# A change to a kernel

A Trainium2 kernel in raw Bass. Each change is traced through the code before it is run; then its result is given, and at the end why.

## The inputs

From the reference program:

~~~python
kernel_name = 'mk_gnn_preln_d4_gnn_r64_3d1b52'
~~~

The reference program's inputs, by name, type and shape:

~~~text
x: float32 [100000, 64]
src: int32 [50000]
dst: int32 [50000]
edge_attr_64: float32 [50000, 64]
L0_gnn_W3: float32 [128, 64]
L0_gnn_b3: float32 [128]
L0_gnn_W4: float32 [64, 128]
L0_gnn_b4: float32 [64]
L1_gnn_W: float32 [64, 64]
L1_gnn_b: float32 [64]
L1_gnn_eps: float32 []
L2_gnn_attn_w: float32 [1, 128]
L2_gnn_temp: float32 [9]
~~~

## The kernel

This version passes the check below. Parts that the changes do not touch are left out, as marked.

~~~python
_N, _E, _D = 100000, 50000, 64
def _build(nc, x, src, dst, edge_attr, W3, b3, W4, b4, W1, b1, eps, attn_w, temp, out):
    import math
    from contextlib import ExitStack
    import concourse.bass as bass
    from concourse import mybir
    f32, f16, i32 = mybir.dt.float32, mybir.dt.float16, mybir.dt.int32
    ALU = mybir.AluOpType
    ACT = mybir.ActivationFunctionType
    AXX = mybir.AxisListType.X
    ds = bass.ds
    P = 128
    N, E, D = _N, _E, _D
    HID = W3.shape[0]
    CH = 14
    NCH = 28
# ... lines 17 to 22 left out
    XC = COLS + 2
    AW = D + 3
# ... lines 25 to 41 left out
    with ctx:
        def sb(name, shape, dt=f32):
            return ctx.enter_context(nc.sbuf_tensor(name, shape, dt))
        def sem(name):
            return ctx.enter_context(nc.semaphore(name))
# ... lines 47 to 64 left out
        X = sb("X", [P, XC, D])
# ... lines 66 to 80 left out
        after = sb("after", [P, COLS])
# ... lines 82 to 123 left out
        mixb = sb("mixb", [P, K3 + 1])
        wk = sb("wk", [P, 1])
        scales = sb("scales", [P, 2, 2, CH])
        lneps = sb("lneps", [P, 1])
        zrow = sb("zrow", [1, AW])
        G = sb("G", [P, 2, CH, AW])
# ... lines 130 to 142 left out
        xm = sb("xm", [P, CH, D])
        st = sb("st", [P, CH, 6])
        lnw = sb("lnw", [P, 6, CH])
# ... lines 146 to 173 left out
        flat = X[:, :, :].rearrange("p a b -> p (a b)")
# ... lines 175 to 198 left out
        edge_slot = [spare[:, :, :], G[:, 1, :, 0:D]]
# ... lines 200 to 203 left out
        row_be = [rowsB, rowsE]
        row_d = [rowsD, G[:, 0, :, :]]
# ... lines 206 to 217 left out
        dve_step = sem("dve_step")
        pool_step = sem("pool_step")
        map_cleared = sem("map_cleared")
        map_init = sem("map_init")
        ends_ready = sem("ends_ready")
        seated = [sem("seated0"), sem("seated1")]
        map_loaded = sem("map_loaded")
        hot_ready = sem("hot_ready")
        hot_used = sem("hot_used")
        counts_made = sem("counts_made")
        look_stored = sem("look_stored")
        found_some = [sem("found_some0"), sem("found_some1")]
        found_all = sem("found_all")
        flags_ready = sem("flags_ready")
        counts_ready = sem("counts_ready")
        seats_ordered = sem("seats_ordered")
        flags_stored = sem("flags_stored")
        counts_stored = sem("counts_stored")
        counts_loaded = sem("counts_loaded")
        short_ready = sem("short_ready")
        looked = [sem("looked0"), sem("looked1")]
        look_done = sem("look_done")
        widths_ready = sem("widths_ready")
        widths_stored = sem("widths_stored")
        widths_loaded = sem("widths_loaded")
        widest_ready = sem("widest_ready")
        widest_stored = sem("widest_stored")
# ... lines 245 to 250 stand in the diff
        gathered_rest, gathered3_rest = sem("gathered_rest"), sem("gathered3_rest")
        used = [sem("used0"), sem("used1")]
        raw_ready = sem("raw_ready")
        raw_stored = [sem("raw_stored0"), sem("raw_stored1")]
        own_loaded = [sem("own_loaded0"), sem("own_loaded1")]
        attr_gathered = [sem("attr_gathered0"), sem("attr_gathered1")]
        attr_stored = [sem("attr_stored0"), sem("attr_stored1")]
        edges_gathered = [sem("edges_gathered0"), sem("edges_gathered1")]
        edges_stored = [sem("edges_stored0"), sem("edges_stored1")]
        ea_loaded = [sem("ea_loaded0"), sem("ea_loaded1")]
        x_loaded = [sem("x_loaded0"), sem("x_loaded1")]
        x_free = [sem("x_free0"), sem("x_free1")]
        out_stored = [sem("out_stored0"), sem("out_stored1")]
        rows_ready = sem("rows_ready")
        stored = {k: sem(f"stored_{k}") for k in "bcd"}
        seats_stored = {k: [sem(f"seats_{k}0"), sem(f"seats_{k}1")] for k in "ae"}
        dense_stored = {k: [sem(f"dense_{k}0"), sem(f"dense_{k}1")] for k in "abcde"}
        var_ready = sem("var_ready")
        scales_ready = sem("scales_ready")
        scaled = sem("scaled")
        sd_ready = sem("sd_ready")
        dif_ready = sem("dif_ready")
        exp_ready = sem("exp_ready")
        mixed_ready = sem("mixed_ready")
# ... lines 275 to 305 left out
        class Reached:
            def __init__(self, eng, name, start=0):
                self.eng, self.reg = eng, eng.alloc_register(name)
                eng.reg_mov(self.reg, start)
            def more(self, n):
                self.eng.reg_add(self.reg, self.reg, n)
                return self.reg
            def skip(self, n):
                self.eng.reg_add(self.reg, self.reg, n)
        FIRST = 1
        sp_waited, pool_waited, pe_waited = sem("sp_waited"), sem("pool_waited"), sem("pe_waited")
# ... lines 317 to 327 left out
        def wide(t, n=D):
            return t.unsqueeze(2).to_broadcast([t.shape[0], t.shape[1], n])
# ... lines 330 to 357 left out
        def _(sp):
            r_used = [Reached(sp, f"sp_used{s}", FIRST) for s in (0, 1)]
            r_xf = [Reached(sp, f"sp_xf{s}", FIRST) for s in (0, 1)]
# ... lines 361 to 389 left out
            def load_tiles(first, last):
                with sp.Fori(first, last) as i:
                    for s in (0, 1):
                        sp.wait_ge(x_free[s], r_xf[s].reg)
                        sp.sem_inc(sp_waited, 1)
                        r_xf[s].skip(1)
                        sp.dma_start(xin[:, s, :, :], nodes(x, (2 * i + s) * TILE)).then_inc(x_loaded[s], 16)
            load_tiles(0, NT // 2 - 1)
            for s in (0, 1):
                sp.wait_ge(x_free[s], r_xf[s].reg)
                sp.sem_inc(sp_waited, 1)
                r_xf[s].skip(1)
# ... lines 402 to 419 left out
            for s in (0, 1):
                sp.wait_ge(x_free[s], r_xf[s].reg)
                sp.sem_inc(sp_waited, 1)
                sp.wait_ge(out_stored[s], FIRST + 16 * NT // 2)
                sp.sem_inc(sp_waited, 1)
            r_fs = Reached(sp, "sp_fs")
            r_st = {k: Reached(sp, f"sp_stored_{k}", FIRST) for k in "bc"}
            r_raw = [Reached(sp, f"sp_raw{s}", FIRST) for s in (0, 1)]
            def load_staged(k, c, s):
                sp.wait_ge(raw_stored[s], r_raw[s].reg)
                sp.sem_inc(sp_waited, 1)
                r_raw[s].skip(16)
                sp.dma_start(G[:, s, :, 0:D], staged_rows(k, c)).then_inc(staged_loaded[s], 16)
            for n, k in enumerate("abc"):
# ... lines 434 to 440 left out
                if k == "a":
                    sp.wait_ge(seats_stored["a"][0], FIRST + 16 * NCH // 2)
                    sp.wait_ge(seats_stored["a"][1], FIRST + 16 * NCH // 2)
# ... lines 444 to 448 left out
                def load_own(c, s, late=False):
                    sp.wait_ge(used[s], r_used[s].reg)
                    sp.sem_inc(sp_waited, 1)
                    r_used[s].skip(1)
# ... lines 453 to 455 left out
                with sp.Fori(0, SPLIT // 2) as i:
                    for s in (0, 1):
                        load_own(2 * i + s, s)
                        r_raw[s].skip(16)
                if k == "a":
                    for m in range(K3):
# ... lines 462 to 465 left out
                        load_own(SPLIT + m, m % 2)
                        for h in (0, 1):
                            sp.wait_ge(staged_stored[h], FIRST + 16 * (m + 1))
                        sp.wait_ge(staged_ready, m + 1)
                        load_staged(k, m, m % 2)
                else:
                    sp.wait_ge(staged_ready, K3 + n)
                    with sp.Fori(0, K3 // 2) as i:
                        for s in (0, 1):
                            load_own(2 * i + (SPLIT + s), s, True)
                            load_staged(k, 2 * i + s, s)
            for s in (0, 1):
                r_used[s].skip(SPLIT // 2)
                r_raw[s].skip(16 * (SPLIT // 2))
            sp.wait_ge(staged_ready, K3 + 3)
            with sp.Fori(0, K3 // 2) as i:
                for s in (0, 1):
                    sp.wait_ge(used[s], r_used[s].reg)
                    sp.sem_inc(sp_waited, 1)
                    r_used[s].skip(1)
                    load_staged("d", 2 * i + s, s)
                    sp.dma_start(own[:, s, :, :], staged_rows("d", 2 * i + s)).then_inc(staged_loaded[s], 16)
            sp.wait_ge(step_done, K2 + 1)
            for n in range(K3):
# ... lines 490 to 495 stand in the diff
                sp.dma_start(seats(alt_e, 0, SPLIT + (n - 1) % K3), dead_rows[(n - 1) % K3]).then_inc(dead_stored, 16)
        @block.gpsimd
        def _(pool):
            r_step = Reached(pool, "pool_steps")
            r_used = [Reached(pool, f"pool_used{s}", FIRST) for s in (0, 1)]
            r_raw = [Reached(pool, f"pool_raw{s}", FIRST) for s in (0, 1)]
            r_lk = [Reached(pool, f"pool_lk{s}") for s in (0, 1)]
            r_fg = Reached(pool, "pool_fg")
            r_fr = Reached(pool, "pool_fr")
            r_fs = Reached(pool, "pool_fs")
            r_sd = Reached(pool, "pool_sd")
            zero = pool.alloc_register("pool_zero")
            bound = pool.alloc_register("pool_bound")
            pool.reg_mov(zero, 0)
            def last_row(table):
                pool.reg_add(bound, zero, table.shape[0] - 1)
            def gather(to, table, index, s):
                pool.indirect_dma_start(to, None, table, bass.IndirectOffsetOnAxis(ap=index, axis=0),
                                        bounds_check=bound, oob_is_err=False).then_inc(s, 16)
            def scatter(table, index, frm, s):
                pool.indirect_dma_start(table, bass.IndirectOffsetOnAxis(ap=index, axis=0), frm, None,
                                        bounds_check=bound, oob_is_err=False).then_inc(s, 16)
            pool.iota(placeI[:, :], pattern=[[1, COLS]], base=0, channel_multiplier=COLS).then_inc(pool_step, 1)
            pool.wait_ge(pool_step, r_step.more(1))
            pool.sem_inc(pool_waited, 1)
            pool.iota(p512[:, :], pattern=[[1, 1]], base=0, channel_multiplier=512).then_inc(pool_step, 1)
            pool.wait_ge(pool_step, r_step.more(1))
            pool.sem_inc(pool_waited, 1)
            pool.iota(iotaN, pattern=[[1, LOB]], base=0, channel_multiplier=LOB).then_inc(pool_step, 1)
            pool.wait_ge(pool_step, r_step.more(1))
            pool.sem_inc(pool_waited, 1)
            pool.iota(iota16[:, :], pattern=[[1, LOB]], base=0, channel_multiplier=0,
                      allow_small_or_imprecise_dtypes=True).then_inc(pool_step, 1)
            pool.wait_ge(pool_step, r_step.more(1))
            pool.sem_inc(pool_waited, 1)
            pool.memset(ident[:, :], 0.0).then_inc(pool_step, 1)
            pool.wait_ge(pool_step, r_step.more(1))
            pool.sem_inc(pool_waited, 1)
            pool.affine_select(out=ident[:, :], in_=ident[:, :], compare_op=ALU.not_equal, fill=1.0,
                               base=0, pattern=[[-1, P]], channel_multiplier=1).then_inc(pool_step, 1)
            pool.wait_ge(pool_step, r_step.more(1))
            pool.sem_inc(pool_waited, 1)
# ... lines 538 to 551 left out
            pool.tensor_copy(lookN[0:NHI, :, 0], smap[0:NHI, :]).then_inc(pool_step, 1)
            pool.wait_ge(pool_step, r_step.more(1))
            pool.sem_inc(pool_waited, 1)
# ... lines 555 to 574 left out
            def look_landed(s):
                pool.wait_ge(looked[s], r_lk[s].more(16 * CH))
                pool.sem_inc(pool_waited, 1)
            with pool.Fori(0, LEVELS + 1):
                pool.wait_ge(flags_ready, r_fl.more(1))
                pool.sem_inc(pool_waited, 1)
                pool.dma_start(flagtab.rearrange("(p j) f -> p (j f)", p=P), flags[:, :]).then_inc(flags_stored, 16)
                pool.wait_ge(counts_ready, r_cr.more(1))
                pool.sem_inc(pool_waited, 1)
                pool.dma_start(counts, cn[:, 0:1]).then_inc(counts_stored, 16)
                pool.wait_ge(counts_stored, r_cs.more(16))
                pool.sem_inc(pool_waited, 1)
                pool.dma_start(row[:, 1, 0:P], counts.rearrange("p o -> o p")).then_inc(counts_loaded, 16)
                pool.wait_ge(flags_stored, r_fls.more(16))
                pool.sem_inc(pool_waited, 1)
                pool.wait_ge(short_ready, r_sh.more(1))
                pool.sem_inc(pool_waited, 1)
# ... lines 592 to 604 left out
            def attr_rows(c):
                last_row(edge_attr)
                for h in (0, 1):
                    if c:
                        pool.wait_ge(attr_stored[h], 16 * c)
                    for j in range(h * half, h * half + half):
                        gather(G[:, 1, j, 0:D], edge_attr, eidx[:, c * CH + j:c * CH + j + 1], attr_gathered[h])
                for h in (0, 1):
                    at = c * CH + h * half
                    pool.wait_ge(attr_gathered[h], 16 * half * (c + 1))
                    pool.dma_start(attr.rearrange("(p j) f -> p j f", p=P)[:, at:at + half, :],
                                   G[:, 1, h * half:h * half + half, 0:D]).then_inc(attr_stored[h], 16)
# ... lines 617 to 621 left out
            for c in range(NCH):
                if c >= 2:
                    pool.wait_ge(x_gathered[c % 2], 16 * CH * (c // 2))
                for j in range(c * CH, c * CH + CH):
                    gather(X[:, j, :], x, dst_gat[:, j:j + 1], x_gathered[c % 2])
            gather(X[:, FC, :], x, fidx[:, F_DST:F_DST + 1], x_front)
            for c in range(HEAD, MID):
                attr_rows(c)
            for k in KINDS:
                for s in (0, 1):
                    pool.wait_ge(dense_stored[k][s], FIRST + 16 * NT // 2)
            for s in (0, 1):
                pool.wait_ge(out_stored[s], FIRST + 16 * NT // 2)
# ... lines 635 to 646 left out
            def refill(k, c):
                pool.tensor_copy(idxs[:, 0, :], idxA[:, ds(c * CH + EARLY, CH)]).then_inc(pool_step, 1)
                pool.wait_ge(pool_step, r_step.more(1))
                pool.sem_inc(pool_waited, 1)
# ... lines 651 to 654 left out
                pool.sem_inc(pool_waited, 1)
                pool.dma_start(staged_rows(k, c), spare[:, :, :]).then_inc(refilled, 16)
                pool.wait_ge(refilled, r_ref.more(16))
                pool.sem_inc(pool_waited, 1)
# ... lines 659 to 664 left out
            r_wide = [Reached(pool, f"pool_wide{h}", FIRST) for h in (0, 1)]
            def stage_rows():
                many = pool.value_load(againI[0:1, 1:2], min_val=0, max_val=1)
                for m in range(K3):
                    last_row(whole)
                    for h in (0, 1):
                        pool.wait_ge(staged_stored[h], r_wide[h].reg)
                        pool.sem_inc(pool_waited, 1)
                        r_wide[h].skip(16)
# ... lines 674 to 676 left out
                    with pool.If(many > 0):
                        for h in (0, 1):
                            pool.wait_ge(staged_stored[h], r_wide[h].reg)
                            pool.sem_inc(pool_waited, 1)
# ... lines 681 to 694 left out
            def sweep(k):
# ... lines 696 to 698 left out
                for c in range(SPLIT):
                    s = c % 2
                    pool.wait_ge(used[s], r_used[s].reg)
                    pool.sem_inc(pool_waited, 1)
                    r_used[s].skip(1)
                    pool.wait_ge(raw_stored[s], r_raw[s].reg)
                    pool.sem_inc(pool_waited, 1)
                    r_raw[s].skip(16)
                    for j in range(CH):
                        to = gathered_rest if k == "d" and s == 1 and j >= HALF_CH else gathered[s]
                        gather(G[:, s, j, 0:D], tab, idxA[:, c * CH + j:c * CH + j + 1], to)
                if k == "c":
                    last_row(edge_attr)
                    for c in range(SPLIT, NCH):
                        s = c % 2
                        pool.wait_ge(used[s], r_used[s].reg)
                        pool.sem_inc(pool_waited, 1)
                        r_used[s].skip(1)
                        for j in range(CH):
                            gather(ea[:, s, j, :], edge_attr, eidx[:, c * CH + j:c * CH + j + 1], edges_late[s])
                for s in (0, 1):
                    if k != "c":
                        r_used[s].skip(K3 // 2)
                    r_raw[s].skip(16 * (K3 // 2))
            def narrow_sweep(table, k, W, done, rest, widths=WI):
                wide_to = pool.value_load(widths[0:1, ds(k, 1)], min_val=0, max_val=COLS)
                last_row(table)
                for i in range(NCH // 2):
                    with pool.If(wide_to > i * (2 * CH)):
                        for s in (0, 1):
                            pool.wait_ge(used[s], r_used[s].reg)
                            pool.sem_inc(pool_waited, 1)
                            r_used[s].skip(1)
                            pool.wait_ge(raw_stored[s], r_raw[s].reg)
                            pool.sem_inc(pool_waited, 1)
                            r_raw[s].skip(16)
                            if i == 0 and s == 0:
                                pool.wait_ge(f_stored, r_fs.reg)
                                pool.sem_inc(pool_waited, 1)
                            for j in range(CH):
                                at = (2 * i + s) * CH + j
                                gather(G[:, s, j, 0:W], table, idxC[:, at:at + 1], rest if s == 1 and j >= HALF_CH else done[s])
            def front_sums(table, at, last, W):
                for s in (0, 1):
                    pool.wait_ge(raw_stored[s], r_raw[s].reg)
                    pool.sem_inc(pool_waited, 1)
# ... lines 745 to 747 left out
            def front_rows(table, col, frm, wait=True):
                pool.wait_ge(f_ready, r_fr.more(1))
                pool.sem_inc(pool_waited, 1)
                last_row(table)
                scatter(table, fidx[:, col:col + 1], frm, f_stored)
                r_fs.skip(16)
                if wait:
                    pool.wait_ge(f_stored, r_fs.reg)
                    pool.sem_inc(pool_waited, 1)
            r_stored = {k: Reached(pool, f"pool_stored_{k}", FIRST) for k in "bcd"}
            for s in (0, 1):
                pool.wait_ge(seats_stored["a"][s], FIRST + 16 * NCH // 2)
            pool.sem_inc(pool_waited, 1)
# ... lines 761 to 766 left out
            pool.sem_inc(pool_waited, 1)
            sweep("b")
            tail_rows(TAIL0, TAIL[0])
            front_sums(raw, F_SEAT, F_TSEAT, D)
            front_rows(tab, F_TAB_W, rowsC[:, 0, :])
            pool.wait_ge(stored["c"], r_stored["c"].more(16 * NCH))
            pool.sem_inc(pool_waited, 1)
            sweep("c")
            front_sums(raw, F_SEAT, F_TSEAT, D)
            front_rows(tab, F_TAB_W, rowsD[:, 0, 0:D])
            pool.wait_ge(stored["d"], r_stored["d"].more(16 * NCH))
            pool.sem_inc(pool_waited, 1)
            pool.wait_ge(zeros_stored, 64)
            pool.wait_ge(step_done, r_sd.more(1))
            pool.sem_inc(pool_waited, 1)
            def attention_end(to):
                front_sums(to, F_SEAT, F_TSEAT, AW)
                front_rows(to, F_SEAT_W, FR[:, 0, :], False)
                pool.wait_ge(step_done, r_sd.more(1))
                pool.sem_inc(pool_waited, 1)
            sweep("d")
            attention_end(alt_d)
            with pool.Fori(1, K2 // 2) as n:
                for table, to, k in ((alt_d, even_d, 2 * n), (even_d, alt_d, 2 * n + 1)):
                    narrow_sweep(table, k, AW, gathered, gathered_rest)
# ... lines 792 to 797 stand in the diff
            front_rows(tab, F_TAB_W, rowsE[:, 0, :])
            r_er = Reached(pool, "pool_er")
            r_es = Reached(pool, "pool_es", 16 * CH * K3)
            def early_rows(a, b):
                if a == 0:
                    pool.wait_ge(early_ready, r_er.more(1))
                    pool.sem_inc(pool_waited, 1)
                last_row(out)
                for j in range(a, b):
                    scatter(out, oidx[:, j:j + 1], rowsA[:, j, :], early_stored)
            def last_step(table, to, k):
                narrow_sweep(table, k, D, gathered3, gathered3_rest, WP)
                early_rows(0, CH - 4)
                pool.wait_ge(dead_stored, 16 * K3)
                pool.sem_inc(pool_waited, 1)
                front_sums(to, F_SEAT, F_TSEAT, D)
                early_rows(CH - 4, CH)
                front_rows(to, F_SEAT_W, FR[:, 0, 0:D], False)
                pool.wait_ge(step_done, r_sd.more(1))
                pool.sem_inc(pool_waited, 1)
            last_step(tab, alt_e, 1)
            with pool.Fori(1, K3 // 2) as n:
                last_step(alt_e, even_e, 2 * n)
                last_step(even_e, alt_e, 2 * n + 1)
            last_step(alt_e, even_e, K3)
            pool.wait_ge(final_ready, 1)
            last_row(out)
            static = range(EARLY)
            for j in static:
                scatter(out, dst_out[:, j:j + 1], X[:, j, :], final_stored)
            scatter(out, fidx[:, F_OUT:F_OUT + 1], X[:, FC, :], final_stored)
            with pool.Fori(1, K3 + 1) as k:
                again = pool.value_load(againI[0:1, ds(k, 1)], min_val=0, max_val=1)
                with pool.If(again > 0):
                    pool.tensor_copy(rowsA[:, :, :], X[:, ds(COLS - k * CH, CH), :])
                    pool.tensor_copy(idxs[:, 0, :], dst_out[:, ds(COLS - k * CH, CH)]).then_inc(pool_step, 1)
                    pool.wait_ge(pool_step, r_step.more(1))
                    pool.sem_inc(pool_waited, 1)
# ... lines 836 to 839 left out
                    pool.sem_inc(pool_waited, 1)
            pool.wait_ge(final_stored, 16 * (len(static) + 1))
        @block.scalar
        def _(act):
# ... lines 844 to 849 left out
            def root(R):
                act.wait_ge(var_ready, r_var.more(1))
                nc.scalar.activation(lnw[:, 4, 0:R], lnw[:, 3, 0:R], ACT.Sqrt, bias=lneps[:, 0:1],
# ... lines 853 to 877 left out
            def store_raw(to, s, W):
                act.wait_ge(raw_ready, r_raw.more(1))
                act.dma_start(to, G[:, s, :, 0:W]).then_inc(raw_stored[s], 16)
# ... lines 881 to 883 left out
            for s in (0, 1):
                act.sem_inc(raw_stored[s], FIRST)
                act.sem_inc(staged_stored[s], FIRST)
                act.sem_inc(out_stored[s], FIRST)
                for k in "abcde":
                    act.sem_inc(dense_stored[k][s], FIRST)
                for k in "ae":
                    act.sem_inc(seats_stored[k][s], FIRST)
            for k in "bcd":
                act.sem_inc(stored[k], FIRST)
# ... lines 894 to 904 left out
            r_be = [Reached(act, f"act_be{s}", FIRST) for s in (0, 1)]
            r_conv = Reached(act, "act_conv")
            r_cc = Reached(act, "act_cc")
            def conv_rows(s):
                act.wait_ge(dense_stored["e"][s], r_be[s].reg)
                r_be[s].skip(16)
                act.wait_ge(conv_ready, r_conv.more(1))
                nc.scalar.activation(row_be[s][:, :, :].rearrange("p a b -> p (a b)"),
# ... lines 913 to 918 left out
            def rows_b(s, first):
                conv_rows(s)
                act.dma_start(node_rows("b", first), row_be[s][:, :, :]).then_inc(dense_stored["b"][s], 16)
            def store_e(s, first):
                act.wait_ge(rows_ready, r_rows.more(1))
                act.dma_start(nodes(out, first), xout[:, s, :, :]).then_inc(out_stored[s], 16)
                act.dma_start(node_rows("e", first), row_be[s][:, :, :]).then_inc(dense_stored["e"][s], 16)
# ... lines 926 to 928 left out
            def dense_half(s, now, before, o, other):
                root(CH)
                turn_copy(CH, TR_OF[o])
                r_conv.skip(1)
                store_a(s, now)
                if before is not None:
                    store_d(s, before)
# ... lines 936 to 947 left out
            dense_half(1, TILES[1], None, 0, TILES[0])
            with act.Fori(1, NT // 2 - 1) as i:
                dense_half(0, 2 * i * TILE, (2 * i - 2) * TILE, 1, (2 * i - 1) * TILE)
                dense_half(1, (2 * i + 1) * TILE, (2 * i - 1) * TILE, 0, 2 * i * TILE)
            dense_half(0, TILES[NT - 2], TILES[NT - 4], 1, TILES[NT - 3])
            act.wait_ge(dense_stored["a"][0], FIRST + 16 * NT // 2)
            act.wait_ge(dense_stored["b"][0], FIRST + 16 * NT // 2)
            act.wait_ge(dense_stored["c"][0], FIRST + 16 * NT // 2)
            dense_half(1, TILES[NT - 1], TILES[NT - 3], 0, TILES[NT - 2])
            turn_copy(CH, TR_OF[1])
            store_d(0, TILES[NT - 2])
            root(CH)
            root(CH)
            act.wait_ge(dense_stored["e"][0], FIRST + 16 * NT // 2)
            act.wait_ge(out_stored[0], FIRST + 16 * NT // 2)
            store_e(1, TILES[NT - 1])
            act.wait_ge(dense_stored["d"][0], FIRST + 16 * NT // 2)
            store_d(1, TILES[NT - 1])
            act.wait_ge(var_ready, r_var.more(1))
            nc.scalar.activation(tmpB[:, :], tmpA[:, :], ACT.Sqrt).then_inc(sd_ready, 1)
            act.wait_ge(var_ready, r_var.more(1))
            nc.scalar.activation(tmpB[:, :], tmpA[:, :], ACT.Sqrt, bias=1.0).then_inc(sd_ready, 1)
            act.wait_ge(var_ready, r_var.more(1))
            nc.scalar.activation(tmpB[:, :], snE[:, :], ACT.Sqrt).then_inc(sd_ready, 1)
            act.wait_ge(seats_cleared, 64)
# ... lines 973 to 984 stand in the diff
                    if k == "a":
                        act.wait_ge(scaled, r_scaled.more(1))
                        act.dma_start(seat_rows(k, c), rows[s][:, :, :]).then_inc(seats_stored[k][s], 16)
                root(CH)
                with act.Fori(0, NCH // 2 - 1) as i:
                    for s in (0, 1):
                        root(CH)
                        scaled_rows(2 * i + s, s)
                root(CH)
                scaled_rows(NCH - 2, 0)
                scaled_rows(NCH - 1, 1)
                root(2)
            seat_pass("a", row_ac)
            def raw_and_hidden(c, s, before=None):
                store_raw(seats(raw, 0, c), s, D)
                if before is not None:
                    store_rows(seat_rows("b", before), rowsB[:, :, :], stored["b"])
                turn_copy(CH, TR_OF[s])
                hidden_relu(CH)
            raw_and_hidden(0, 0)
            with act.Fori(0, NCH // 2 - 1) as i:
                raw_and_hidden(2 * i + 1, 1, 2 * i)
                raw_and_hidden(2 * i + 2, 0, 2 * i + 1)
            raw_and_hidden(NCH - 1, 1, NCH - 2)
            store_rows(seat_rows("b", NCH - 1), rowsB[:, :, :], stored["b"])
# ... lines 1010 to 1068 left out
            seat_pass("e", row_be)
# ... lines 1070 to 1079 left out
        def _(pe):
# ... lines 1081 to 1162 left out
            r_rows.skip(1)
            dense_linear(1)
            with pe.Fori(0, NT // 2 - 1):
                dense_products(0)
                r_rows.skip(2)
                dense_linear(0)
                dense_products(1)
                r_rows.skip(2)
# ... lines 1171 to 1174 left out
            with pe.Fori(0, NCH // 2):
                for s in (0, 1):
                    pe.wait_ge(mixed_ready, r_mix.more(1))
                    pe.sem_inc(pe_waited, 1)
                    hidden([agg, xm][s], CH, TR_OF[s])
# ... lines 1180 to 1217 left out
        def _(dve):
# ... lines 1219 to 1223 left out
            r_stored = {k: Reached(dve, f"dve_st_{k}", FIRST) for k in "bcd"}
            r_seats = {k: [Reached(dve, f"dve_seats_{k}{s}", FIRST) for s in (0, 1)] for k in "ae"}
# ... lines 1226 to 1239 left out
            def nth():
                steps[0] += 1
                return steps[0]
            def fresh():
                dve.sem_clear(dve_step)
                steps[0] = 0
            for s in (0, 1):
                dve.sem_inc(used[s], FIRST)
                dve.sem_inc(x_free[s], FIRST)
# ... lines 1249 to 1261 left out
            for k, w in enumerate(mix):
                v.memset(mixb[:, k:k + 1], w)
# ... lines 1264 to 1268 left out
            v.memset(X[:, FC + 1:XC, :], 0.0)
# ... lines 1270 to 1370 left out
            with dve.Fori(1, NCH) as c:
                fresh()
# ... lines 1373 to 1382 left out
            def spread_of(xr, R):
                m_sum, m_dif, m2, var = (lnw[:, k, 0:R] for k in range(4))
# ... lines 1385 to 1397 left out
            def norm(xr, to, R):
                m_sum, sd, rs = (lnw[:, k, 0:R] for k in (0, 4, 5))
                spread_of(xr, R)
                for a0, a1 in (PARTS if R == CH else [(0, R)]):
                    v.scalar_tensor_tensor(xm[:, a0:a1, :], wide(m_sum[:, a0:a1]), -0.5, xr[:, a0:a1, :], ALU.mult, ALU.add)
# ... lines 1403 to 1405 left out
                v.scalar_tensor_tensor(to, xm[:, 0:R, :], 0.0, wide(rs), ALU.max, ALU.mult).then_inc(dve_step, 1)
                dve.wait_ge(dve_step, nth())
            def xcols(c):
                return X[:, ds(c * CH, CH), :]
            def dots(to, R, which=(0, 1)):
                for k in which:
                    v.tensor_tensor(xm[:, 0:R, :], to[:, :, 0:D], flat_rows(attn[:, k * D:(k + 1) * D], R),
                                    ALU.mult).then_inc(dve_step, 1)
                    dve.wait_ge(dve_step, nth())
                    v.tensor_reduce(to[:, :, D + k:D + k + 1], xm[:, 0:R, :], AXX, ALU.add).then_inc(dve_step, 1)
# ... lines 1416 to 1420 left out
            def stage_a(to, xr, dv, R, ready):
                norm(xr, to, R)
                v.tensor_tensor(to, to, wide(dv), ALU.mult).then_inc(dve_step, 1)
# ... lines 1424 to 1426 left out
            def dense_a(s):
                dve.wait_ge(x_loaded[s], r_xl[s].more(16))
                dve.wait_ge(dense_stored["c"][s], r_dc[s].reg)
                r_dc[s].skip(16)
# ... lines 1431 to 1434 left out
            def dense_c(s):
                xs = xin[:, s, :, :]
                r_conv.skip(1)
                dve.wait_ge(conv_copied, r_cc.more(1))
                v.tensor_tensor(xs, xs, row_be[s][:, :, :], ALU.add).then_inc(dve_step, 1)
# ... lines 1440 to 1443 left out
            def dense_d(s):
                xs = xin[:, s, :, :]
                after_linear(xs, CH, TR_OF[s])
                dve.wait_ge(dense_stored["d"][s], r_dd[s].reg)
                r_dd[s].skip(16)
# ... lines 1449 to 1451 left out
            def dense_e(s):
                xs = xin[:, s, :, :]
                dve.wait_ge(dense_stored["b"][s], r_db[s].more(16))
                norm(xs, row_be[s][:, :, :], CH)
                dve.wait_ge(out_stored[s], r_do[s].reg)
                r_do[s].skip(16)
                v.scalar_tensor_tensor(xout[:, s, :, :], row_be[s][:, :, :], mixb[:, 0:1], xs, ALU.mult, ALU.add).then_inc(dve_step, 1)
# ... lines 1459 to 1475 left out
            def stage_d(xr, R, ready, T=TR):
                after_linear(xr, R, T)
                dve.wait_ge(stored["d"], r_stored["d"].reg)
                if ready is rows_ready:
                    r_stored["d"].skip(16)
# ... lines 1481 to 1483 left out
            def stage_e(to, xr, R, ready):
                norm(xr, to, R)
                v.scalar_tensor_tensor(xr, to, mixb[:, 0:1], xr, ALU.mult, ALU.add).then_inc(dve_step, 1)
                dve.wait_ge(dve_step, nth())
                dve.sem_inc(ready, 1)
            r_da, r_db, r_dc, r_dd = ([Reached(dve, f"dve_dense_{k}{s}", FIRST) for s in (0, 1)] for k in "abcd")
            r_do = [Reached(dve, f"dve_dense_out{s}", FIRST) for s in (0, 1)]
# ... lines 1491 to 1498 left out
            def dense_pairs(n):
                with dve.Fori(0, n):
                    fresh()
# ... lines 1502 to 1746 left out
            for k in "abcde":
                for s in (0, 1):
                    dve.wait_ge(dense_stored[k][s], FIRST + 16 * NT // 2)
# ... lines 1750 to 1781 left out
            r_scaled = Reached(dve, "dve_scaled")
            r_x = [Reached(dve, f"dve_x{s}") for s in (0, 1)]
            def scales_of(c, s, by=None):
                sc, off = scales[:, s, 0, :], scales[:, s, 1, :]
                dve.wait_ge(sd_ready, r_sd.more(1))
                v.reciprocal(sc, lnw[:, 4, :]).then_inc(dve_step, 1)
                dve.wait_ge(dve_step, nth())
                if by is not None:
                    v.tensor_tensor(sc, sc, by, ALU.mult).then_inc(dve_step, 1)
                    dve.wait_ge(dve_step, nth())
                v.scalar_tensor_tensor(off, lnw[:, 0, :], -0.5, sc, ALU.mult, ALU.mult).then_inc(dve_step, 1)
                dve.wait_ge(dve_step, nth())
                dve.sem_inc(scales_ready, 1)
            def rows_of_a(c, s, first=False):
                dve.wait_ge(x_gathered[s], r_x[s].more(16 * CH))
                v.tensor_copy(chn[:, 0, :], dinv[:, ds(c * CH, CH)])
                spread_of(xcols(c), CH)
                if not first:
                    dve.wait_ge(scaled, r_scaled.more(1))
                scales_of(c, s, chn[:, 0, :])
            fresh()
            for s in (0, 1):
                rows_of_a(s, s, True)
            with dve.Fori(1, NCH // 2) as i:
                fresh()
                for s in (0, 1):
                    rows_of_a(2 * i + s, s)
            r_scaled.skip(2)
# ... lines 1810 to 1834 left out
            for s in (0, 1):
                dve.wait_ge(seats_stored["a"][s], FIRST + 16 * NCH // 2)
            stage_a(rowsA[:, 0:2, :], X[:, FC:XC, :], dinv[:, FC:XC], 2, f_rows)
# ... lines 1838 to 1851 left out
            def sums(s, W, go, j0, j1):
                for j in range(j0, j1):
                    before = carry[:, 0:W] if j == j0 else G[:, s, j - 1, 0:W]
                    v.scalar_tensor_tensor(G[:, s, j, 0:W], before, go[:, j:j + 1], G[:, s, j, 0:W],
                                           ALU.mult, ALU.add).then_inc(dve_step, 1)
                    dve.wait_ge(dve_step, nth())
                v.tensor_copy(carry[:, 0:W], G[:, s, j1 - 1, 0:W]).then_inc(dve_step, 1)
                dve.wait_ge(dve_step, nth())
            def chain(s, W, go, j0=0, j1=CH):
                for j in range(j0, j1):
                    before = carry[:, 0:W] if j == 0 else G[:, s, j - 1, 0:W]
                    v.scalar_tensor_tensor(G[:, s, j, 0:W], before, go[:, j:j + 1], G[:, s, j, 0:W],
                                           ALU.mult, ALU.add).then_inc(dve_step, 1)
                    dve.wait_ge(dve_step, nth())
                if j1 == CH:
                    dve.sem_inc(raw_ready, 1)
                    v.tensor_copy(carry[:, 0:W], G[:, s, CH - 1, 0:W]).then_inc(dve_step, 1)
# ... lines 1869 to 1881 left out
            def stage_b(m, o, dv, R, ready, s=None):
                v.tensor_tensor(agg[:, 0:R, :], m, o, ALU.add).then_inc(dve_step, 1)
                dve.wait_ge(dve_step, nth())
                if s is not None:
                    dve.sem_inc(used[s], 1)
                v.tensor_tensor(agg[:, 0:R, :], agg[:, 0:R, :], wide(dv), ALU.mult).then_inc(dve_step, 1)
                dve.wait_ge(dve_step, nth())
                dve.sem_inc(mixed_ready, 1)
                dve.wait_ge(stored["b"], r_stored["b"].reg)
                if s is not None:
                    r_stored["b"].skip(16)
                dve.wait_ge(conv_ready, r_conv.more(1))
                v.tensor_tensor(rowsB[:, 0:R, :], TR[:, 0:R * D].rearrange("p (a b) -> p a b", b=D),
                                wide(dv), ALU.mult).then_inc(dve_step, 1)
                dve.wait_ge(dve_step, nth())
                dve.sem_inc(ready, 1)
            mixed = [agg, xm]
# ... lines 1899 to 1903 left out
            def sums_a(c, s, late):
# ... lines 1905 to 1910 left out
                v.tensor_tensor(mixed[s][:, :, :], G[:, s, :, 0:D], own[:, s, :, :], ALU.add).then_inc(dve_step, 1)
                dve.wait_ge(dve_step, nth())
                dve.sem_inc(used[s], 1)
                v.tensor_tensor(mixed[s][:, :, :], mixed[s][:, :, :], wide(chn[:, 2 * s + 1, :]), ALU.mult).then_inc(dve_step, 1)
                dve.wait_ge(dve_step, nth())
                dve.sem_inc(mixed_ready, 1)
            def rows_of_b(s):
                dve.wait_ge(stored["b"], r_stored["b"].reg)
                r_stored["b"].skip(16)
                dve.wait_ge(conv_ready, r_conv.more(1))
                v.tensor_tensor(rowsB[:, :, :], TR_OF[s][:, 0:CH * D].rearrange("p (a b) -> p a b", b=D),
                                wide(chn[:, 2 * s + 1, :]), ALU.mult).then_inc(dve_step, 1)
# ... lines 1923 to 1926 left out
            with dve.Fori(0, SPLIT // 2 - 1) as i:
                fresh()
# ... lines 1929 to 1936 left out
            with dve.Fori(SPLIT // 2, NCH // 2 - 1) as i:
                fresh()
# ... lines 1939 to 1951 left out
            def stage_c(m, o, dv, xr, R, ready, s=None):
                v.tensor_tensor(agg[:, 0:R, :], m, o, ALU.add).then_inc(dve_step, 1)
                dve.wait_ge(dve_step, nth())
                if s is not None:
                    dve.sem_inc(used[s], 1)
                parts = PARTS if R == CH else [(0, R)]
                for a0, a1 in parts:
                    end = v.tensor_tensor(agg[:, a0:a1, :], agg[:, a0:a1, :], wide(dv[:, a0:a1]), ALU.mult)
# ... lines 1960 to 1969 left out
                dve.wait_ge(stored["c"], r_stored["c"].reg)
                if s is not None:
                    r_stored["c"].skip(16)
# ... lines 1973 to 1975 left out
            for first, last, late in ((0, SPLIT, False), (SPLIT, NCH, True)):
                with dve.Fori(first // 2, last // 2) as i:
                    fresh()
                    for s in (0, 1):
# ... lines 1980 to 1986 left out
                        stage_c(G[:, s, :, 0:D], own[:, s, :, :], chn[:, 1, :], xcols(c), CH,
# ... lines 1988 to 1990 left out
            stage_c(FR[:, :, 0:D], fown[:, :, :], dinv[:, FC:XC], X[:, FC:XC, :], 2, f_ready)
# ... lines 1992 to 1995 left out
            def sums_c(c, s, late):
                g = G[:, s, :, 0:D]
# ... lines 1998 to 2015 left out
            def rows_of_d(c, s):
                stage_d(xcols(c), CH, rows_ready, TR_OF[s])
# ... lines 2018 to 2021 left out
            with dve.Fori(0, SPLIT // 2 - 1) as i:
                fresh()
# ... lines 2024 to 2031 left out
            with dve.Fori(SPLIT // 2, NCH // 2 - 1) as i:
                fresh()
# ... lines 2034 to 2046 left out
            stage_d(X[:, FC:XC, :], 2, f_ready)
# ... lines 2048 to 2081 left out
            def step_d(k, first=False):
# ... lines 2083 to 2088 left out
                def attention_chunk(c, s, late=False):
                    g = G[:, s, :, :]
# ... lines 2091 to 2102 left out
                def attention_piece(c, s, j0, j1, parts, late):
                    n = j1 - j0
                    g = G[:, s, :, :]
# ... lines 2106 to 2146 left out
                    for a0, a1 in parts:
                        end = v.tensor_tensor(g[:, a0:a1, :], g[:, a0:a1, :], wide(p_all[:, a0:a1], AW), ALU.mult)
# ... lines 2149 to 2156 left out
                    for a0, a1 in parts:
                        end = v.tensor_tensor(agg[:, a0:a1, :], g[:, a0:a1, 0:D], wide(rw_all[:, a0:a1]), ALU.mult)
# ... lines 2159 to 2162 left out
                    for a0, a1 in parts:
                        part = X[:, ds(c * CH + a0, a1 - a0), :]
                        end = v.tensor_tensor(part, part, agg[:, a0:a1, :], ALU.add)
                    end.then_inc(dve_step, 1)
                    dve.wait_ge(dve_step, nth())
                if first:
                    for start, stop, late in ((0, SPLIT, False), (SPLIT, NCH, True)):
                        with dve.Fori(start // 2, stop // 2) as i:
                            fresh()
# ... lines 2172 to 2174 left out
                else:
                    wide_to = dve.value_load(WI[0:1, ds(k, 1)], min_val=0, max_val=COLS)
                    dve.reg_mov(at_pair, 0)
                    with dve.Fori(0, NCH // 2) as i:
                        with dve.If(i * (2 * CH) + wide_to > COLS - 2 * CH):
                            fresh()
# ... lines 2181 to 2184 left out
                fresh()
# ... lines 2186 to 2229 left out
                dve.wait_ge(dve_step, nth())
                dve.sem_inc(to_turn, 1)
                dve.wait_ge(exp_ready, r_exp.more(1))
                v.tensor_scalar(FR[:, 0, :], FR[:, 0, :], fm[:, 6:7], None, ALU.mult).then_inc(dve_step, 1)
                dve.wait_ge(dve_step, nth())
                dve.wait_ge(turned, r_turned.more(1))
                v.scalar_tensor_tensor(FR[:, 0, :], MI[:, 128:128 + AW], fm[:, 7:8], FR[:, 0, :],
                                       ALU.mult, ALU.add).then_inc(dve_step, 1)
                dve.wait_ge(dve_step, nth())
                dve.sem_inc(f_ready, 1)
                v.reciprocal(fm[:, 4:5], FR[:, 0, D + 2:D + 3]).then_inc(dve_step, 1)
                dve.wait_ge(dve_step, nth())
                v.tensor_tensor(fm[:, 2:3], fm[:, 4:5], FR[:, 0, D + 1:D + 2], ALU.mult).then_inc(dve_step, 1)
                dve.wait_ge(dve_step, nth())
                v.tensor_tensor(fm[:, 4:5], fm[:, 4:5], wk[:, :], ALU.mult).then_inc(dve_step, 1)
                dve.wait_ge(dve_step, nth())
                v.scalar_tensor_tensor(X[:, FC, :], FR[:, 0, 0:D], fm[:, 4:5], X[:, FC, :],
                                       ALU.mult, ALU.add).then_inc(dve_step, 1)
                dve.wait_ge(dve_step, nth())
                next_seats()
                spread()
                dve.wait_ge(f_stored, r_fs.more(16))
            fresh()
            step_d(1, True)
            begin()
# ... lines 2255 to 2279 stand in the diff
            dve.wait_ge(dve_step, nth())
            stage_e(rowsE[:, 0:2, :], X[:, FC:XC, :], 2, f_ready)
            dve.wait_ge(f_stored, r_fs.more(16))
            begin()
            r_es = Reached(dve, "dve_es")
            def early_copy(k):
                v.tensor_copy(ok[:, :], again[:, ds(k, 1)]).then_inc(dve_step, 1)
                dve.wait_ge(dve_step, nth())
                v.tensor_scalar(oidx[:, :], dst_out[:, ds(COLS - k * CH, CH)], ok[:, 0:1], None, ALU.add)
                v.tensor_copy(rowsA[:, :, :], X[:, ds(COLS - k * CH, CH), :]).then_inc(dve_step, 1)
                dve.wait_ge(dve_step, nth())
                dve.sem_inc(early_ready, 1)
            def last_chunk(c, s):
                g = G[:, s, :, 0:D]
                v.tensor_copy(chn[:, 0, :], cols(cont, c))
                v.tensor_copy(chn[:, 2, :], dnorm[:, ds(c * CH, CH)])
                v.tensor_copy(chn[:, 1, :], cols(snE, c)).then_inc(dve_step, 1)
                dve.wait_ge(dve_step, nth())
                for j0, j1 in PIECES[s]:
                    parts = PARTS if s == 0 else [(j0, j1)]
                    if j0 == 0:
                        dve.wait_ge(gathered3[s], r_gat3[s].more(16 * j1))
                    else:
                        dve.wait_ge(gathered3_rest, r_rest3.more(16 * (j1 - j0)))
                    for a0, a1 in parts:
                        end = v.tensor_tensor(g[:, a0:a1, :], g[:, a0:a1, :], wide(chn[:, 1, a0:a1]), ALU.mult)
# ... lines 2306 to 2308 left out
                    for a0, a1 in parts:
                        end = v.tensor_tensor(g[:, a0:a1, :], g[:, a0:a1, :], wide(chn[:, 2, a0:a1]), ALU.mult)
# ... lines 2311 to 2314 left out
                    for a0, a1 in parts:
                        part = X[:, ds(c * CH + a0, a1 - a0), :]
                        end = v.scalar_tensor_tensor(part, g[:, a0:a1, :], wk[:, 0:1], part, ALU.mult, ALU.add)
# ... lines 2318 to 2321 left out
            def dead_chunk(n):
                r = dead_rows[n]
                at = EARLY + n * CH
                for a0, a1 in PARTS:
                    end = v.tensor_tensor(r[:, a0:a1, :], r[:, a0:a1, :], wide(late_sn[:, at + a0:at + a1]), ALU.mult)
                end.then_inc(dve_step, 1)
                dve.wait_ge(dve_step, nth())
                for j in range(CH):
                    before = late_sum[:, 0:D] if j == 0 else r[:, j - 1, :]
                    v.scalar_tensor_tensor(r[:, j, :], before, cont[:, at + j:at + j + 1], r[:, j, :],
# ... lines 2332 to 2335 left out
                for a0, a1 in PARTS:
                    end = v.tensor_tensor(r[:, a0:a1, :], r[:, a0:a1, :], wide(dnorm[:, at + a0:at + a1]), ALU.mult)
                end.then_inc(dve_step, 1)
                dve.wait_ge(dve_step, nth())
            def carried(n):
# ... lines 2341 to 2343 left out
                v.tensor_tensor(t, flat_rows(late_sum[:, 0:D], CH), wide(late_go[:, at:at + CH]), ALU.mult).then_inc(dve_step, 1)
# ... lines 2345 to 2348 left out
            def dead_out(n):
                at = EARLY + n * CH
                for a0, a1 in PARTS:
                    part = X[:, at + a0:at + a1, :]
                    end = v.scalar_tensor_tensor(part, dead_rows[n][:, a0:a1, :], base[:, 0:1], part, ALU.mult, ALU.add)
                end.then_inc(dve_step, 1)
                dve.wait_ge(dve_step, nth())
            def head():
                v.tensor_copy(wk[:, :], mixb[:, 1:2])
# ... lines 2358 to 2365 left out
                for i in range(SPLIT // 2):
                    fresh()
# ... lines 2368 to 2381 left out
            def step_e(k):
                v.tensor_copy(wcol[:, :], WB[:, ds(k, 1)])
                v.tensor_copy(wk[:, :], mixb[:, ds(k, 1)]).then_inc(dve_step, 1)
# ... lines 2385 to 2387 left out
                with dve.Fori(0, NCH // 2) as i:
                    with dve.If(i * (2 * CH) + todo > COLS - 2 * CH):
                        fresh()
# ... lines 2391 to 2395 left out
                fresh()
# ... lines 2397 to 2401 left out
                v.scalar_tensor_tensor(X[:, FC, :], FR[:, 0, 0:D], wk[:, 0:1], X[:, FC, :], ALU.mult, ALU.add).then_inc(dve_step, 1)
# ... lines 2403 to 2411 left out
            with dve.Fori(1, K3 + 1) as k:
                fresh()
# ... lines 2414 to 2434 left out
~~~

## The check

Each version is built for the chip and then run in the instruction-level simulator with its race detector on. The run must end, and the outputs must be finite and agree with the reference within bounds. A version can fail by a data race, a semaphore race, a deadlock, NaN or inf, wrong values, a read of memory that it has not written, or a refusal by the build. The simulator fills memory that was never written with NaN and refuses most reads of bytes that still belong to an earlier tile.

## Change 1, to the kernel above

~~~diff
--- before.py
+++ after.py
@@ -245,6 +245,9 @@
         widest_loaded = sem("widest_loaded")
         order_ready = sem("order_ready")
         x_gathered = [sem("x_gathered0"), sem("x_gathered1")]
+        added = [sem("added0"), sem("added1")]
+        last_rows = sem("last_rows")
+        SHARE = CH - 3
         x_front = sem("x_front")
         gathered = [sem("gathered0"), sem("gathered1")]
         gathered3 = [sem("gathered3_0"), sem("gathered3_1")]
@@ -490,6 +493,7 @@
                 sp.dma_start(dead_rows[n], staged_rows("e", n)).then_inc(dead_gathered, 16)
             for c in range(NCH):
                 sp.wait_ge(scaled, NCH + c + 1)
+                sp.wait_ge(last_rows, c + 1)
                 sp.dma_start(seat_rows("e", c), row_be[c % 2][:, :, :]).then_inc(seats_stored["e"][c % 2], 16)
             for n in range(K3):
                 sp.wait_ge(dead_ready, n + 1)
@@ -792,6 +796,12 @@
                     attention_end(to)
             narrow_sweep(alt_d, K2, AW, gathered, gathered_rest)
             attention_end(even_d)
+            for c in range(NCH):
+                s = c % 2
+                part = X[:, c * CH:c * CH + CH, :]
+                pool.wait_ge(scaled, NCH + c + 1)
+                pool.wait_ge(last_rows, c + 1)
+                pool.scalar_tensor_tensor(part, row_be[s][:, :, :], mixb[:, 0:1], part, ALU.mult, ALU.add).then_inc(added[s], 1)
             for s in (0, 1):
                 pool.wait_ge(seats_stored["e"][s], FIRST + 16 * NCH // 2)
             pool.sem_inc(pool_waited, 1)
@@ -973,12 +983,16 @@
             r_scales, r_scaled = Reached(act, "act_scales"), Reached(act, "act_scaled")
             def seat_pass(k, rows):
                 r_to = [Reached(act, f"act_pass_{k}{s}", FIRST) for s in (0, 1)]
+                r_added = [Reached(act, f"act_added_{k}{s}", FIRST) for s in (0, 1)]
                 def scaled_rows(c, s):
                     act.wait_ge(seats_stored[k][s], r_to[s].reg)
                     r_to[s].skip(16)
                     act.wait_ge(scales_ready, r_scales.more(1))
+                    if k == "e":
+                        act.wait_ge(added[s], r_added[s].reg)
+                        r_added[s].skip(1)
                     part = X[:, ds(c * CH, CH), :]
-                    for j in range(CH):
+                    for j in range(CH if k == "a" else SHARE):
                         last = nc.scalar.activation(rows[s][:, j, :], part[:, j, :], ACT.Relu,
                                                     bias=scales[:, s, 1, j:j + 1], scale=scales[:, s, 0, j:j + 1])
                     last.then_inc(scaled, 1)
@@ -2255,25 +2269,28 @@
             with dve.Fori(2, K2 + 1) as k:
                 fresh()
                 step_d(k)
-            def add_rows(c, s):
-                dve.wait_ge(scaled, r_scaled.more(1))
-                part = xcols(c)
-                v.scalar_tensor_tensor(part, row_be[s][:, :, :], mixb[:, 0:1], part, ALU.mult, ALU.add).then_inc(dve_step, 1)
-                dve.wait_ge(dve_step, nth())
-            def rows_of_e(c, s, before=None):
+            def rows_of_e(c, s):
                 spread_of(xcols(c), CH)
-                if before is not None:
-                    add_rows(before, s)
                 scales_of(c, s)
-            fresh()
+                part = X[:, c * CH + SHARE:c * CH + CH, :]
+                v.scalar_tensor_tensor(xm[:, SHARE:CH, :], wide(lnw[:, 0, SHARE:CH]), -0.5, part,
+                                       ALU.mult, ALU.add).then_inc(dve_step, 1)
+                dve.wait_ge(dve_step, nth())
+                if c >= 2:
+                    dve.wait_ge(seats_stored["e"][s], FIRST + 16 * (c // 2))
+                    dve.wait_ge(added[s], FIRST + c // 2)
+                v.scalar_tensor_tensor(row_be[s][:, SHARE:CH, :], xm[:, SHARE:CH, :], 0.0,
+                                       wide(scales[:, s, 0, SHARE:CH]), ALU.max, ALU.mult).then_inc(dve_step, 1)
+                dve.wait_ge(dve_step, nth())
+                dve.sem_inc(last_rows, 1)
             for s in (0, 1):
-                rows_of_e(s, s)
-            with dve.Fori(1, NCH // 2) as i:
-                fresh()
-                for s in (0, 1):
-                    rows_of_e(2 * i + s, s, 2 * i + (s - 2))
+                dve.sem_inc(added[s], FIRST)
+            for c in range(NCH):
+                if c % 2 == 0:
+                    fresh()
+                rows_of_e(c, c % 2)
             for s in (0, 1):
-                add_rows(NCH - 2 + s, s)
+                dve.wait_ge(added[s], FIRST + NCH // 2)
             for s in (0, 1):
                 dve.wait_ge(seats_stored["e"][s], FIRST + 16 * NCH // 2)
             v.tensor_copy(idxC[:, :], idxA[:, :]).then_inc(dve_step, 1)
~~~

### Trace

1. Hunks in order.
- Semaphores: adds `added[0..1]`, `last_rows`, and the constant `SHARE = 11`.
- SP: the "e" store of chunk c also waits `last_rows >= c + 1`.
- Pool: 28 new `scalar_tensor_tensor` instructions, reading `row_be[s]`, `mixb[:, 0:1]` and X chunk c, writing X chunk c, incrementing `added[s]`.
- ScalarE: pass "e" waits `added[s]`, and activates only rows j 0..10.
- VectorE: `add_rows` goes. `rows_of_e` makes j 11..13 through `xm` into `row_be[s]` and increments `last_rows`. The `Fori` becomes a Python loop, and the tail waits `added[s] >= FIRST + 14`.

2. Coverage of `row_be[s]`. ScalarE writes `rows[s][:, j, :]` for j in 0..10. VectorE writes `row_be[s][:, SHARE:CH, :]`, j 11..13. Together that is 14 rows, with no overlap. SP waits for `scaled >= NCH + c + 1` and `last_rows >= c + 1`, so both writers precede the store. Pass "a" keeps `range(CH)` and contributes 28 to `scaled`, so pass "e" starts at 29; SP's old threshold agrees.

3. Values of the VectorE rows. `scales_of` with `by=None` gives sc = 1/lnw[4] and off = -0.5·lnw[0]·sc. ScalarE computes relu(sc·x + off). VectorE computes max(x - 0.5·lnw[0], 0)·sc. With sc positive these are equal, and `norm` uses the same form. lnw[0] still belongs to chunk c: only `spread_of` of the next chunk rewrites it, later on VectorE. The `xm` write is followed by `wait_ge(dve_step, nth())` before its read. Shapes are [P, 3, 64] on every operand, with `wide` giving [P, 3, 64] from [P, 3].

4. `scales` reuse: is the lost wait on `scaled` missed? `add_rows(before, s)` used to wait for `scaled` of c-2 before `scales_of(c, s)` overwrote `scales[:, s]`. Now the first write of that buffer follows only `dve.wait_ge(sd_ready, ...)`. ScalarE's printed order is root0, root1, rows0, root2, rows1, root3, rows2, up to root26, rows25, root27, rows26, rows27. For c=2, root2 stands behind rows0; for c=15, root15 is behind rows13; for c=27, root27 is behind rows25. So `sd_ready` of chunk c comes from an instruction behind all readers of `scales[:, s]` for c-2. The Trainium skill's PSUM page calls the ScalarE queue strict FIFO, and its tensor-engine page says only TensorE reorders. The single increment on `last` relies on the same completion order for its ten earlier activations. With that order the removed wait has a substitute.

5. `row_be` reuse by ScalarE. Chunk c waits `seats_stored["e"][s] >= FIRST + 16*(c//2)` and `added[s] >= FIRST + c//2`. For c=0 and 1 that is FIRST, supplied by `dve.sem_inc(added[s], FIRST)`. For c=2 it is FIRST+1, Pool's add of chunk 0. For c=27 it is FIRST+13, the add of chunk 25, the thirteenth on s=1. Both readers, the DMA and Pool, are finished before the overwrite.

6. `row_be` reuse by VectorE. For c>=2 it waits the same two levels. For c<2 no such wait stands. Could an older reader of `rowsB` or `rowsE` be live? The two-row `stage_b` waits `stored["b"]` at a register already advanced 28 times, so all "b" row stores have landed; `dense_stored[k][s]` was waited in full for every k. Any earlier ScalarE work precedes root0, which VectorE has observed through `sd_ready`. Before the change ScalarE's first overwrite hung on `scales_ready` sent from this same VectorE point, with a first seats wait already met by FIRST. The new writer therefore knows at least what the old one learnt from VectorE.

7. X chunk c. Readers before the Pool write: `spread_of(xcols(c))` and the `part` read on VectorE, both ahead of `last_rows`; ScalarE's activations, ahead of `scaled`. Pool waits both. `last_rows` comes after `wait_ge(dve_step, nth())`, so it marks completion and not just dispatch. While Pool writes chunk c, the others touch chunk c+1 or later, which are other columns. Later VectorE readers follow `added[s] >= FIRST + 14`, which is all 14 adds per side. Pool's final scatters of X follow `final_ready`, which comes later from VectorE.

8. Pool's neighbours. The adds stand between `attention_end(even_d)` and the wait on `seats_stored["e"]`. The GPSIMD page warns that consecutive Pool instructions are no barrier between cores when one reads partitions that another core wrote. Here each add works on a different chunk, and reads rows made by other engines. `rowsE` is later rewritten by `stage_e`, after the `added` tail wait, so Pool's last read of `row_be[1]` is closed.

9. Is the Pool instruction legal? Its operands are SBUF: `row_be[s]`, `X`, and `mixb[:, 0:1]`, a [P, 1] scalar; PSUM is not touched. `mixb` and X are f32 by default. The Trainium skill does not say whether GpSimd takes `scalar_tensor_tensor`; it only gives elementwise work there as slower. This is a residual risk of a build refusal that no printed line decides. `mixb` was memset by VectorE long before its `last_rows` increments.

10. Deadlock trace. Chunk 0: VectorE sends var, ScalarE root0, VectorE gets sd0, sends `scales_ready`, writes its rows, `last_rows`=1. Chunk 1: var1, root1, then ScalarE does rows0, which needs `scales_ready` 1 and `added` FIRST: both present. SP stores chunk 0; Pool adds chunk 0. VectorE finishes chunk 1 without needing them. Chunk 2: var2, root2 behind rows0, `scales_ready` 3, then VectorE waits store 0 and add 0, which need only `scaled` 29 and `last_rows` 1. Chunk 15: it waits store 13 and add 13; rows13 precede root15 and `last_rows` 14 was sent two chunks back. Chunk 27: it waits store 25 and add 25, both free. rows26 and rows27 need `scales_ready` 27 and 28 and adds 24 and 25; all come. Pool reaches its loop after `step_done` of step K2, sent before VectorE starts the pass, and no VectorE wait in step K2 needs the new adds.

11. Semaphore race questions. Can `added[s]` reach a level by different increments? Pool's add of chunk c needs `scaled` c and `last_rows` c, both sent after the waits at FIRST + c//2 on ScalarE and VectorE, so no later add can fill them. The initial FIRST precedes `last_rows`, hence any Pool increment. For `seats_stored["e"][s]`, the store of chunk c needs `last_rows` c+1, sent after VectorE's wait at 16·(c//2), so two DMAs of one side never overlap on that count. `scaled` and `last_rows` each grow in order from one engine.

12. `fresh()` clears `dve_step` on even c. Each chunk ends with a wait on its last VectorE step, and the waits sit on VectorE itself, so the clear follows them. Python-int slices `c * CH + SHARE` end at 27·14+14 = 392, the end of the seat columns. Inside `spread_of` the left-out lines are unchanged, and it accepted both index kinds through `ds`. `r_scaled` is no longer advanced; no printed line after the pass waits by it.

13. Weighing. Every new buffer access has an ordering edge, and the counts close at first, middle and last chunk. The riskiest access is the overwrite of `scales[:, s]` without a wait on `scaled`; it is closed by `sd_ready` from `root(c)`, which stands behind `scaled_rows(c - 2)` in ScalarE's FIFO. What remains is the acceptance of the Pool instruction. The forecast is a pass.

Verdict before the run: it passes the check (chance of passing: 80 in 100).

### Result

The version was refused by the build.

~~~text
ValueError: I-7410: Engine Pool is invalid for TensorScalarPtr instruction. Must be DVE. A scalar_tensor_tensor runs only on the Vector engine (DVE), and the compiler refuses the program. Use nc.vector.scalar_tensor_tensor
  line 2449, in kernel: _build(nc, *args, out)
  line 501, in _build: @block.gpsimd
  line 804, in _: pool.scalar_tensor_tensor(part, row_be[s][:, :, :], mixb[:, 0:1], part, ALU.mult, ALU.add).then_inc(added[s], 1)
~~~

## Trying a fix

Step 9 left this refusal open; I-7410 decides it. Line 804, change 1's `pool.scalar_tensor_tensor`, becomes TensorScalarPtr, which Engine Pool may not run. Here Pool gets two `tensor_tensor` instructions instead: multiply, then add. Scaling `row_be[s]` in place needs no scratch, but must follow chunk c's store and precede `added[s]`.

~~~diff
--- before.py
+++ after.py
@@ -802,5 +802,11 @@
                 pool.wait_ge(scaled, NCH + c + 1)
                 pool.wait_ge(last_rows, c + 1)
-                pool.scalar_tensor_tensor(part, row_be[s][:, :, :], mixb[:, 0:1], part, ALU.mult, ALU.add).then_inc(added[s], 1)
+                pool.wait_ge(seats_stored["e"][s], FIRST + 16 * (c // 2 + 1))
+                pool.sem_inc(pool_waited, 1)
+                scaled_row = row_be[s][:, :, :].rearrange("p a b -> p (a b)")
+                pool.tensor_tensor(scaled_row, scaled_row, mixb[:, 0:1].to_broadcast([P, CH * D]), ALU.mult).then_inc(pool_step, 1)
+                pool.wait_ge(pool_step, r_step.more(1))
+                pool.sem_inc(pool_waited, 1)
+                pool.tensor_tensor(part, part, row_be[s][:, :, :], ALU.add).then_inc(added[s], 1)
             for s in (0, 1):
                 pool.wait_ge(seats_stored["e"][s], FIRST + 16 * NCH // 2)
~~~

The forbidden instruction is gone, and product then add keeps the formula. Store c needs only `scaled` and `last_rows`, so Pool's new wait closes no cycle; store c + 2 needs the add of c. The `pool_step` wait separates the two operations. Remaining risks are the broadcast form on Pool and a fault that the refusal hid, perhaps in the VectorE rows or the `scales` reuse. A pass is more likely. Chance of passing: 77 in 100.

The patched version passed the check.

The pass confirms that the build accepts both Pool `tensor_tensor` instructions, broadcast operand included, and that the simulator finds no fault in this order; the patched version was not run on a chip. The patch cures the refusal and keeps the add on Pool. It gives up an overlap: chunk c's add now waits for chunk c's store, which only the in-place scaling of `row_be[s]` requires.

## Why change 1 failed

The rule that decides the case is the build's own, stated in its message: this operation belongs to the Vector engine alone. It concerns the pair of engine and instruction. Operands in SBUF, agreeing shapes and complete waits cannot satisfy it.

Before the change `add_rows` issued the same operation through `v`, which kept it legal. The refusal comes while `_build` runs, so it tests no wait or count.

On a chip. The build refuses this version, so no program exists and nothing reaches a chip.

The trace in hindsight. Step 9 reached the right place and passed over it. It asked "Is the Pool instruction legal?" but kept the doubt only as "a residual risk", and step 13 then forecast a pass.

What went unchecked was whether this instruction may run on Pool at all; the step looked at memory, dtype and scalar shape instead. The printed code gave a warning, though not a proof. In the kernel before the change, each printed `scalar_tensor_tensor` is issued through `v`, while Pool's printed compute instructions are `iota`, `memset`, `affine_select` and `tensor_copy`. Knowing the builder's engine rule would have decided the case.

The ordering work in steps 4 to 8 and 10 to 11 concerns events after the build, and the refusal tests none of it. The patched version keeps those waits, but its Pool loop adds a wait for the store and writes `row_be[s]`, so its pass supports them only in part. The runs showed no second fault.

To carry over. When an edit moves an instruction from one engine to another, check that the instruction itself is allowed on the new engine before tracing any semaphore. In this build `scalar_tensor_tensor` is VectorE only, while a `tensor_tensor` multiply followed by a `tensor_tensor` add is accepted on Pool.
